# A change to a kernel

A Trainium2 kernel in raw Bass. Each change is traced through the code before it is run; then its result is given, and at the end why.

## The inputs

The reference program's inputs, by name, type and shape:

~~~text
x: float32 [128, 128, 384]
adj: bool [128, 128, 128]
L0_gnn_W: float32 [12, 384, 32]
L0_gnn_b: float32 [32]
L0_gnn_w_src: float32 [12, 32, 1]
L0_gnn_w_dst: float32 [12, 32, 1]
L0_gnn_H_w: float32 [384, 384]
L0_gnn_H_b: float32 [384]
L1_gnn_Wq: float32 [384, 384]
L1_gnn_bq: float32 [384]
L1_gnn_Wk: float32 [384, 384]
L1_gnn_bk: float32 [384]
L1_gnn_Wv: float32 [384, 384]
L1_gnn_bv: float32 [384]
L1_gnn_Wf: float32 [384, 384]
L1_gnn_bf: float32 [384]
~~~

## The kernel

This version passes the check below. Parts that the changes do not touch are left out, as marked.

~~~python
from contextlib import ExitStack
import concourse.bass as bass
from concourse import mybir
ALU = mybir.AluOpType
ACT = mybir.ActivationFunctionType
AX_X = mybir.AxisListType.X
F32 = mybir.dt.float32
BF16 = mybir.dt.bfloat16
F16 = mybir.dt.float16
I32 = mybir.dt.int32
RMAX = bass.bass_isa.ReduceOp.max
U8 = mybir.dt.uint8
P = 128
UNROLL = 4
EPS = 1e-5
MASKED0 = -999.0
NEG = -9e15
SLOPE = 0.2
PS = 1024.0
HS = 1024.0
W_TOP, V_TOP = 2.0 ** 13, 2.0 ** 5
W_H, W_G, W_Q, W_K, W_V, W_F, V0, V1, M_GB = range(9)
def program(nc, x, adj, W, b, w_src, w_dst, HwT, H_b, Wq, bq, Wk, bk, Wv, bv, Wf, bf, out):
    NB, N, D = x.shape
    E = b.shape[0]
    A = D // E
    HEADS = 6
    DH = D // HEADS
    KC = D // P
    HP = P // DH
    AB = 512 // N
    assert N == P and KC == 3 and A == 12 and E == 32 and HP == 2 and NB % UNROLL == 0
    SCALE = float(DH) ** -0.5
    with ExitStack() as ctx:
        def sb(name, shape, dt=F32):
            return ctx.enter_context(nc.sbuf_tensor(name, shape, dt))
        def sem(name):
            return ctx.enter_context(nc.semaphore(name))
# ... lines 39 to 46 left out
        fac = sb("fac", [P, 8])
        qkb = sb("qkb", [P, 2, KC])
        bvr = sb("bvr", [P, D])
        bfr = sb("bfr", [P, D])
        b0r = sb("b0r", [P, E])
# ... lines 52 to 54 left out
        sel_b = sb("sel_b", [96, P], BF16)
        hb = sb("hb", [96, D])
        hbp = sb("hbp", [96, D], BF16)
# ... lines 58 to 60 left out
        xin = sb("xin", [P, 4, D])
# ... lines 62 to 66 left out
        sg = sb("sg", [P, 2, D])
        hq = sb("hq", [P, 2, D])
        c0 = sb("c0", [P, 2, D])
        h0T = sb("h0T", [P, 2, 2, KC, N], F16)
        th = sb("th", [P, 2, D])
        ths = sb("ths", [P, 2, D])
        hp32 = sb("hp32", [P, 2, A, E])
        hp = sb("hp", [P, 2, 2, A, E + 1], F16)
        sd32 = sb("sd32", [P, 2 * A])
        sdn = sb("sdn", [P, 2, 3, 32], BF16)
        sdp = sb("sdp", [96, 2, N], BF16)
        u2 = sb("u2", [P, 2, A, N])
        lk = sb("lk", [P, 2, A, N])
        p0 = sb("p0", [P, 2, A, N])
        p0T = sb("p0T", [P, 2, 2, A, N], F16)
        mx0 = sb("mx0", [P, 2, A])
        rd0 = sb("rd0", [P, 2, A])
        feat = sb("feat", [P, 2, D])
        fneg = sb("fneg", [P, 2, D])
        fexp = sb("fexp", [P, 2, D])
        fg = sb("fg", [P, 2, D])
        eg = sb("eg", [P, 2, D])
        x1 = sb("x1", [P, 2, D])
        x1b = sb("x1b", [P, 2, D])
        h1 = sb("h1", [P, 2, D])
        h1T = sb("h1T", [P, 2, 2, KC, N], F16)
        qkT = sb("qkT", [P, 2, 2, KC, N])
        vp32 = sb("vp32", [P, 2, HEADS, DH])
        vp = sb("vp", [P, 2, 2, HEADS, DH + 1], F16)
        p1 = sb("p1", [P, 2, HP, KC, N])
        p1T = sb("p1T", [P, 2, 2, HP, KC, N], F16)
        mx1 = sb("mx1", [P, 2, HP, KC])
        mxn = sb("mxn", [P, 2, HP, KC])
        rd1 = sb("rd1", [P, 2, HEADS])
        cx = sb("cx", [P, 2, D])
        cxT = sb("cxT", [P, 2, 2, KC, N], F16)
        res = sb("res", [P, 2, D])
        bst = [sb(f"bst{i}", [P, 2, 6]) for i in range(2)]
        mv = [sb(f"mv{i}", [P, 2, 2]) for i in range(2)]
        ve = [sb(f"ve{i}", [P, 2, 1]) for i in range(2)]
        rstd = [sb(f"rstd{i}", [P, 2, 1]) for i in range(2)]
        nmr = [sb(f"nmr{i}", [P, 2, 1]) for i in range(2)]
        ps = ctx.enter_context(nc.psum_tensor("ps", [P, 8, 512], F32))
        def bank(i, n=N, k=KC):
            return ps[:, i, 0:k * n].rearrange("p (c n) -> p c n", n=n)
        B_H0T, B_GATE, B_H, B_SD, B_CTXT, B_OUT, B_PV1, B_PV0, B_H1T, B_V = 4, 4, 6, 3, 2, 0, 5, 5, 3, 7
        B_P1T, B_QK, B_P0T, B_SC = 0, 1, 4, 0
        Z_BANKS = (2, 3, 7)
        def w32(m):
            return (u2, p0, lk)[m // 2][:, m % 2, 0:KC * D // N, :].rearrange("p a n -> p (a n)").rearrange(
                "p (c n) -> p c n", n=D)
# ... lines 118 to 127 left out
        scales_done = sem("scales_done")
        weights_done = sem("weights_done")
        x_loaded = [sem(f"x_loaded{i}") for i in range(4)]
        adj_loaded = [sem(f"adj_loaded{i}") for i in range(4)]
        stored = [sem(f"stored{i}") for i in range(2)]
        names = """bn0_done aggr0_done ve0_done rstd0_done nmr0_done h0_done xh_done mask_done
            h0T_mm h0T_done H_mm th_done hp_done gate_mm tg_done ths_done sd32_done sdhi_done sdr1_done
            sdmid_done sdlo_done sdT_mm sd_done h0Th_done h1Th_done cxTh_done z_mm u2a_done u2_done lka_done lk_done mx0a_done mx0_done p0a_done p0_done
            p0Ta_mm p0T_mm p0Tah_done p0Th_done p0Ta_done p0T_done p1Th_done hph_done hpl_done vh_done vl_done pv0_mm rd0_done feat_done fneg_done fexp_done fg_done fc_done eg_done x1_done sg_done hq_done hg_done c0_done
            bn1_done aggr1_done ve1_done rstd1_done nmr1_done h1_done x1b_done h1T_mm h1T_done qk_mm qk_done
            v_mm v_done sc_mm mx1_done mxn_done p1_done p1T_mm p1T_done pv1_mm rd1_done cx_done cxT_mm cxT_done
            out_mm res_done""".split()
        s = {n: sem(n) for n in names}
        def after(eng, name, g):
            if not isinstance(g, int) or 0 <= g < NB:
                eng.wait_ge(s[name], g + 1)
        def steps(eng, body):
            def fixed(t):
                body(t, t % UNROLL, t // UNROLL, lambda k: 0 <= t - k < NB)
            for t in range(-1, 2 * UNROLL):
                fixed(t)
            with eng.Fori(2, NB // UNROLL - 1) as turn:
                for j in range(UNROLL):
                    body(turn * UNROLL + j, j, turn, lambda k: True)
            for t in range(NB - UNROLL, NB + 3):
                fixed(t)
        block = ctx.enter_context(nc.Block())
        @block.sync
        def _(sp):
            def load(g, slot):
                sp.dma_start(xin[:, slot, :], x[g]).then_inc(x_loaded[slot], 16)
                sp.dma_start(adj8[:, slot, :], adj[g]).then_inc(adj_loaded[slot], 16)
            def on_rows(v, rows):
                return v.rearrange("(o n) -> o n", o=1).to_broadcast([rows, v.shape[0]])
            load(0, 0)
            for n, (dst, src) in enumerate([
                    (w32(W_H), W), (w32(W_G), HwT), (w32(W_Q), Wq), (w32(W_K), Wk), (w32(W_V), Wv), (w32(W_F), Wf), (hb[:], on_rows(H_b, 96)), (b0r[:], on_rows(b, P)), (bvr[:], on_rows(bv, P)),
                    (w_ds[:, 0, :], on_rows(w_dst, P)), (w_ds[:, 1, :], on_rows(w_src, P)),
                    (qkb[:, 0, :], bq), (qkb[:, 1, :], bk), (bfr[:], on_rows(bf, P))]):
                sp.dma_start(dst, src).then_inc(w_loaded[n], 16)
            load(1, 1)
            def body(t, j, turn, live):
                if live(-2):
                    after(sp, "xh_done", t - 2)
                    after(sp, "mask_done", t - 2)
                    load(t + 2, (j + 2) % 4)
                if live(3):
                    after(sp, "res_done", t - 3)
                    sp.dma_start(out[t - 3], res[:, (j - 3) % 2, :]).then_inc(stored[(j - 3) % 2], 16)
            steps(sp, lambda t, j, turn, live: None if isinstance(t, int) and t < 0 else body(t, j, turn, live))
            for i in range(2):
                sp.wait_ge(stored[i], 16 * (NB // 2))
        @block.gpsimd
        def _(pool):
# ... lines 182 to 193 left out
            for r in range(3):
                for m, first in ((sel_d, 0), (one_s, A)):
# ... lines 196 to 198 left out
                    count += 1
                    pool.wait_ge(setup_pool, count)
                nc.gpsimd.affine_select(out=sel_b[:], in_=sel_b[:], compare_op=ALU.not_equal, fill=1.0,
                                        base=-32 * r, pattern=[[0, P]], channel_multiplier=1).then_inc(setup_pool, 1)
                count += 1
                pool.wait_ge(setup_pool, count)
            nc.gpsimd.memset(sdn[:], 0.0).then_inc(setup_pool, 1)
            pool.wait_ge(maxima_done, 1)
            nc.gpsimd.partition_all_reduce(wall[:], wmax[:], P, RMAX).then_inc(maxima_spread, 1)
            for n in (9, 10, 13):
                pool.wait_ge(w_loaded[n], 16)
            def body(t, j, turn, live):
                if live(1):
                    after(pool, "tg_done", t - 1)
                if live(0):
                    after(pool, "h0_done", t)
                    nc.gpsimd.tensor_tensor(xh[:, j % 2, :], xin[:, j, :], h0[:, j, :], ALU.add).then_inc(s["xh_done"], 1)
                if live(1):
                    g, i, k = t - 1, (j - 1) % 2, (j - 1) % 4
                    nc.gpsimd.tensor_scalar(sg[:, i, :], tg[:, i, :], 1.0, 0.5, ALU.add, ALU.mult).then_inc(s["sg_done"], 1)
                    nc.gpsimd.tensor_scalar(hq[:, i, :], h0[:, k, :], 1.0, 1.0, ALU.add, ALU.mult).then_inc(s["hq_done"], 1)
                    after(pool, "sg_done", g)
                    after(pool, "hq_done", g)
                    nc.gpsimd.tensor_tensor(hq[:, i, :], hq[:, i, :], sg[:, i, :], ALU.mult).then_inc(s["hg_done"], 1)
                    after(pool, "hg_done", g)
                    nc.gpsimd.tensor_tensor(c0[:, i, :], xh[:, i, :], hq[:, i, :], ALU.subtract).then_inc(s["c0_done"], 1)
                if live(2):
                    g, i = t - 2, (j - 2) % 2
                    after(pool, "ve1_done", g)
                    nc.gpsimd.tensor_tensor(rstd[1][:, i, :], ve[1][:, i, :], mhalf[:], ALU.pow).then_inc(s["rstd1_done"], 1)
                if live(0):
                    after(pool, "th_done", t)
                    after(pool, "sd32_done", t - 1)
                    nc.gpsimd.tensor_tensor(ths[:], th[:, j % 2, :].unsqueeze(1).to_broadcast([P, 2, D]), w_ds[:],
                                            ALU.mult).then_inc(s["ths_done"], 1)
                if live(-1):
                    g, i, k = t + 1, (j + 1) % 2, (j + 1) % 4
                    pool.wait_ge(adj_loaded[k], 16 * (turn + (1 if j == 3 else 0)) + 16)
                    after(pool, "sc_mm", g - 4)
                    after(pool, "ve0_done", g)
                    nc.gpsimd.tensor_tensor(rstd[0][:, i, :], ve[0][:, i, :], mhalf[:], ALU.pow).then_inc(s["rstd0_done"], 1)
                    nc.gpsimd.tensor_scalar(maskb[:, k, :], adj8[:, k, :], -1.0, -NEG, ALU.add,
                                            ALU.mult).then_inc(s["mask_done"], 1)
                if live(2):
                    g, i = t - 2, (j - 2) % 2
                    after(pool, "x1_done", g)
                    after(pool, "res_done", g - 2)
                    nc.gpsimd.tensor_tensor(x1b[:, i, :], x1[:, i, :], bfr[:], ALU.add).then_inc(s["x1b_done"], 1)
                if live(0):
                    after(pool, "hph_done", t)
                    nc.gpsimd.tensor_tensor(hp[:, j % 2, 1, :, 0:E], hp32[:, j % 2], hp[:, j % 2, 0, :, 0:E],
                                            ALU.subtract).then_inc(s["hpl_done"], 1)
                if live(2):
                    after(pool, "vh_done", t - 2)
                    nc.gpsimd.tensor_tensor(vp[:, j % 2, 1, :, 0:DH], vp32[:, j % 2], vp[:, j % 2, 0, :, 0:DH],
                                            ALU.subtract).then_inc(s["vl_done"], 1)
            steps(pool, body)
        @block.scalar
        def _(act):
            act.wait_ge(scales_done, 1)
            act.wait_ge(weights_done, 1)
            def body(t, j, turn, live):
                a, b_, c, d = t, t - 1, t - 2, t - 3
                i0, i1 = j % 2, (j + 1) % 2
                if live(2):
                    after(act, "fneg_done", c)
                    nc.scalar.activation(fexp[:, i0, :], fneg[:, i0, :], ACT.Exp).then_inc(s["fexp_done"], 1)
                if live(1):
                    after(act, "z_mm", b_)
                    after(act, "lk_done", b_ - 2)
                    after(act, "lka_done", b_ - 2)
                    nc.scalar.mul(u2[:, i1, 2 * AB:A, :], bank(Z_BANKS[2], k=AB), SLOPE).then_inc(s["u2_done"], 1)
                    nc.scalar.mul(u2[:, i1, 0:2 * AB, :],
                                  ps[:, Z_BANKS[0]:Z_BANKS[0] + 2, :].rearrange("p b (c n) -> p (b c) n", n=N),
                                  SLOPE).then_inc(s["u2a_done"], 1)
                if live(3):
                    after(act, "p1T_mm", d)
                    nc.scalar.mul(p1T[:, i1, 0], p1T_banks, PS).then_inc(s["p1Th_done"], 1)
                if live(0):
                    after(act, "H_mm", a)
                    after(act, "ths_done", a - 2)
                    nc.scalar.activation(th[:, i0, :], ps[:, B_H, 0:D], ACT.Tanh,
                                         scale=inv[:, W_H:W_H + 1]).then_inc(s["th_done"], 1)
                if live(2):
                    after(act, "nmr1_done", c)
                    after(act, "h1T_mm", c - 2)
                    nc.scalar.activation(h1[:, i0, :], x1[:, i0, :], ACT.Relu, bias=nmr[1][:, i0, :],
                                         scale=rstd[1][:, i0, :]).then_inc(s["h1_done"], 1)
                if live(0):
                    after(act, "gate_mm", a)
                    after(act, "sg_done", a - 2)
                    nc.scalar.activation(tg[:, i0, :], ps[:, B_GATE, 0:D], ACT.Tanh,
                                         scale=fac[:, W_G:W_G + 1]).then_inc(s["tg_done"], 1)
                if live(0):
                    after(act, "hp_done", a)
                    nc.scalar.copy(hp[:, i0, 0, :, 0:E], hp32[:, i0]).then_inc(s["hph_done"], 1)
                if live(2):
                    after(act, "h1T_mm", c)
                    nc.scalar.mul(h1T[:, i0, 0], bank(B_H1T), HS).then_inc(s["h1Th_done"], 1)
                if live(3):
                    after(act, "cxT_mm", d)
                    nc.scalar.copy(cxT[:, i1, 0], bank(B_CTXT)).then_inc(s["cxTh_done"], 1)
                if live(1):
                    after(act, "p0T_mm", b_ - 2)
                    for part, heads in heads_of.items():
                        after(act, f"mx0{part}_done", b_)
                        for h in range(heads.start, heads.stop):
                            last = nc.scalar.activation(p0[:, i1, h, :], lk[:, i1, h, :], ACT.Exp, bias=mx0[:, i1, h:h + 1])
                        last.then_inc(s[f"p0{part}_done"], 1)
                if live(-1):
                    after(act, "nmr0_done", t + 1)
                    after(act, "hq_done", t - 3)
                    after(act, "xh_done", t - 3)
                    nc.scalar.activation(h0[:, (j + 1) % 4, :], xin[:, (j + 1) % 4, :], ACT.Relu,
                                         bias=nmr[0][:, i1, :], scale=rstd[0][:, i1, :]).then_inc(s["h0_done"], 1)
                if live(0):
                    after(act, "sdT_mm", a)
                    after(act, "z_mm", a - 2)
                    nc.scalar.copy(sdp[:, i0, :], sdT_bank).then_inc(s["sd_done"], 1)
                if live(2):
                    after(act, "v_done", c)
                    nc.scalar.copy(vp[:, i0, 0, :, 0:DH], vp32[:, i0]).then_inc(s["vh_done"], 1)
                if live(1):
                    for part, heads in heads_of.items():
                        after(act, f"p0T{part}_mm", b_)
                        nc.scalar.mul(p0T[:, i1, 0, heads, :], p0T_banks[part], PS).then_inc(s[f"p0T{part}h_done"], 1)
                if live(2):
                    after(act, "mxn_done", c)
# ... lines 327 to 332 left out
                if live(-1):
                    after(act, "h0T_mm", t + 1)
                    nc.scalar.mul(h0T[:, i1, 0], bank(B_H0T), HS).then_inc(s["h0Th_done"], 1)
            steps(act, body)
        @block.vector
        def _(dve):
            count = 0
            def chain(instruction):
                nonlocal count
                count += 1
                instruction.then_inc(setup_dve, 1)
                dve.wait_ge(setup_dve, count)
# ... lines 345 to 383 left out
            def norm(k, src, g, i, between):
                nc.vector.bn_stats(bst[k][:, i, :], src).then_inc(s[f"bn{k}_done"], 1)
                after(dve, f"bn{k}_done", g)
                between()
                nc.vector.bn_aggr(mv[k][:, i, :], bst[k][:, i, :]).then_inc(s[f"aggr{k}_done"], 1)
                after(dve, f"aggr{k}_done", g)
                nc.vector.tensor_scalar(ve[k][:, i, :], mv[k][:, i, 1:2], EPS, None, ALU.add).then_inc(s[f"ve{k}_done"], 1)
            def norm_bias(k, g, i):
                after(dve, f"rstd{k}_done", g)
                nc.vector.scalar_tensor_tensor(nmr[k][:, i, :], mv[k][:, i, 0:1], -1.0, rstd[k][:, i, :],
                                               ALU.mult, ALU.mult).then_inc(s[f"nmr{k}_done"], 1)
            def low_part(name, low, source, scale, high, g):
                after(dve, f"{name}h_done", g)
                nc.vector.scalar_tensor_tensor(low, source, scale, high, ALU.mult,
                                               ALU.subtract).then_inc(s[f"{name}_done"], 1)
            pv1 = ps[:, B_PV1, 0:HEADS * (DH + 1)].rearrange("p (h e) -> p h e", e=DH + 1)
            def body(t, j, turn, live):
                a, b_, c, d = t, t - 1, t - 2, t - 3
                i0, i1 = j % 2, (j + 1) % 2
                if live(2):
                    pv = ps[:, B_PV0, 0:A * (E + 1)].rearrange("p (a e) -> p a e", e=E + 1)
                    after(dve, "pv0_mm", c)
                    nc.vector.reciprocal(rd0[:, i0, :], pv[:, :, E:E + 1]).then_inc(s["rd0_done"], 1)
                    after(dve, "rd0_done", c)
                    nc.vector.scalar_tensor_tensor(feat[:, i0, :].rearrange("p (a e) -> p a e", e=E), pv[:, :, 0:E],
                                                   inv[:, V0:V0 + 1], rd0[:, i0, :].unsqueeze(2).to_broadcast([P, A, E]),
                                                   ALU.mult, ALU.mult).then_inc(s["feat_done"], 1)
                    after(dve, "feat_done", c)
                    nc.vector.tensor_scalar(fneg[:, i0, :], feat[:, i0, :], 0.0, None, ALU.min).then_inc(s["fneg_done"], 1)
                if live(0):
                    low_part("h0T", h0T[:, i0, 1], bank(B_H0T), HS, h0T[:, i0, 0], a)
                if live(2):
                    after(dve, "c0_done", c)
                    nc.vector.scalar_tensor_tensor(fg[:, i0, :], feat[:, i0, :], 0.0, sg[:, i0, :], ALU.max,
                                                   ALU.mult).then_inc(s["fg_done"], 1)
                    after(dve, "fg_done", c)
                    nc.vector.tensor_tensor(fg[:, i0, :], fg[:, i0, :], c0[:, i0, :], ALU.add).then_inc(s["fc_done"], 1)
                    after(dve, "fexp_done", c)
                    nc.vector.tensor_tensor(eg[:, i0, :], fexp[:, i0, :], sg[:, i0, :], ALU.mult).then_inc(s["eg_done"], 1)
                    after(dve, "eg_done", c)
                    after(dve, "fc_done", c)
                    after(dve, "x1b_done", c - 2)
                    after(dve, "h1_done", c - 2)
                    nc.vector.tensor_tensor(x1[:, i0, :], eg[:, i0, :], fg[:, i0, :], ALU.add).then_inc(s["x1_done"], 1)
                def leaky_last():
                    if live(1):
                        after(dve, "u2_done", b_)
                        after(dve, "p0_done", b_ - 2)
                        nc.vector.scalar_tensor_tensor(lk[:, i1, 2 * AB:A, :], bank(Z_BANKS[2], k=AB), MASKED0,
                                                       u2[:, i1, 2 * AB:A, :], ALU.max, ALU.max).then_inc(s["lk_done"], 1)
                if live(2):
                    after(dve, "x1_done", c)
# ... lines 436 to 440 left out
                if live(1):
                    after(dve, "u2a_done", b_)
                    after(dve, "p0_done", b_ - 2)
                    nc.vector.scalar_tensor_tensor(
                        lk[:, i1, 0:2 * AB, :],
                        ps[:, Z_BANKS[0]:Z_BANKS[0] + 2, :].rearrange("p b (c n) -> p (b c) n", n=N), MASKED0,
                        u2[:, i1, 0:2 * AB, :], ALU.max, ALU.max).then_inc(s["lka_done"], 1)
                if live(2):
                    norm_bias(1, c, i0)
                def values():
                    if live(0):
                        after(dve, "th_done", a)
                        nc.vector.scalar_tensor_tensor(hp32[:, i0], ps[:, B_H, 0:D].rearrange("p (a e) -> p a e", e=E),
                                                       fac[:, W_H:W_H + 1], b0r[:].unsqueeze(1).to_broadcast([P, A, E]),
                                                       ALU.mult, ALU.add).then_inc(s["hp_done"], 1)
                if live(-1):
                    k = (j + 1) % 4
                    dve.wait_ge(x_loaded[k], 16 * (turn + (1 if j == 3 else 0)) + 16)
                    norm(0, xin[:, k, :], t + 1, i1, values)
                else:
                    values()
                if live(3):
                    after(dve, "pv1_mm", d)
                    nc.vector.reciprocal(rd1[:, i1, :], pv1[:, :, DH:DH + 1]).then_inc(s["rd1_done"], 1)
                    after(dve, "rd1_done", d)
                    nc.vector.tensor_tensor(cx[:, i1, :].rearrange("p (h e) -> p h e", e=DH), pv1[:, :, 0:DH],
                                            rd1[:, i1, :].unsqueeze(2).to_broadcast([P, HEADS, DH]),
                                            ALU.mult).then_inc(s["cx_done"], 1)
                if live(1):
                    after(dve, "lka_done", b_)
                    nc.vector.tensor_reduce(mx0[:, i1, 0:2 * AB], lk[:, i1, 0:2 * AB, :], AX_X, ALU.max,
                                            negate=True).then_inc(s["mx0a_done"], 1)
                if live(2):
                    low_part("h1T", h1T[:, i0, 1], bank(B_H1T), HS, h1T[:, i0, 0], c)
                if live(3):
                    low_part("cxT", cxT[:, i1, 1], bank(B_CTXT), 1.0, cxT[:, i1, 0], d)
                if live(1):
                    after(dve, "lk_done", b_)
                    nc.vector.tensor_reduce(mx0[:, i1, 2 * AB:A], lk[:, i1, 2 * AB:A, :], AX_X, ALU.max,
                                            negate=True).then_inc(s["mx0_done"], 1)
                if live(-1):
                    norm_bias(0, t + 1, i1)
                if live(0):
                    hi, mid, lo = (sdn[:, i0, r, 0:2 * A] for r in range(3))
                    after(dve, "ths_done", a)
                    nc.vector.tensor_reduce(sd32[:], ths[:].rearrange("p k (a e) -> p (k a) e", e=E), AX_X,
                                            ALU.add).then_inc(s["sd32_done"], 1)
                    after(dve, "sd32_done", a)
                    after(dve, "sdT_mm", a - 2)
# ... lines 490 to 493 left out
                    nc.vector.tensor_copy(mid, sd32[:]).then_inc(s["sdmid_done"], 1)
                    after(dve, "sdmid_done", a)
                    nc.vector.tensor_tensor(lo, sd32[:], mid, ALU.subtract).then_inc(s["sdlo_done"], 1)
                if live(2):
                    after(dve, "v_mm", c)
                    nc.vector.scalar_tensor_tensor(vp32[:, i0], ps[:, B_V, 0:D].rearrange("p (h e) -> p h e", e=DH),
                                                   fac[:, W_V:W_V + 1], bvr[:].rearrange("p (h e) -> p h e", e=DH),
                                                   ALU.mult, ALU.add).then_inc(s["v_done"], 1)
                if live(3):
                    after(dve, "out_mm", d)
                    after(dve, "x1b_done", d)
                    if not isinstance(d, int) or d >= 2:
                        dve.wait_ge(stored[i1], 32 * turn + 16 * ((j - 3) // 2))
                    nc.vector.scalar_tensor_tensor(res[:, i1, :], ps[:, B_OUT, 0:D], fac[:, W_F:W_F + 1], x1b[:, i1, :],
                                                   ALU.mult, ALU.add).then_inc(s["res_done"], 1)
                if live(2):
                    after(dve, "qk_mm", c)
                    nc.vector.scalar_tensor_tensor(qkT[:, i0, :, :, :],
                                                   ps[:, B_QK:B_QK + 2, 0:KC * N].rearrange("p b (c n) -> p b c n", n=N),
                                                   inv[:, W_Q:W_Q + 1], qkb[:].unsqueeze(3).to_broadcast([P, 2, KC, N]),
                                                   ALU.mult, ALU.add).then_inc(s["qk_done"], 1)
                if live(2):
                    scores = ps[:, B_SC:B_SC + 2, 0:KC * N].rearrange("p b (c n) -> p b c n", n=N)
                    after(dve, "sc_mm", c)
                    nc.vector.tensor_reduce(mx1[:, i0, :, :], scores, AX_X, ALU.max).then_inc(s["mx1_done"], 1)
                    after(dve, "mx1_done", c)
                    nc.vector.tensor_scalar(mxn[:, i0, :, :], mx1[:, i0, :, :], -SCALE, None, ALU.mult).then_inc(s["mxn_done"], 1)
                if live(1):
                    for part, heads in heads_of.items():
# ... lines 523 to 525 left out
        def _(pe):
# ... lines 527 to 529 left out
            def transposes(dst, src):
                for c in range(KC):
                    last = nc.tensor.transpose(dst[:, c, :], src[:, c * P:(c + 1) * P], ident[:])
                return last
            def values_of(dst, pT, v):
                mm(dst, pT[:, 0, :], v[:, 0, :], start=True, stop=False)
                mm(dst, pT[:, 0, :], v[:, 1, :], start=False, stop=False)
                return mm(dst, pT[:, 1, :], v[:, 0, :], start=False, stop=True)
            def project(dst, name, xT, w, g, start=True):
                after(pe, f"{name}h_done", g)
                for c in range(KC):
                    for n, part in enumerate((whi, wlo)):
                        mm(dst, xT[:, 0, c, :], part[:, w, c, :], start=(start and c == 0 and n == 0), stop=False)
                after(pe, f"{name}_done", g)
                for c in range(KC):
                    last = mm(dst, xT[:, 1, c, :], whi[:, w, c, :], start=False, stop=(c == KC - 1))
                return last
            def body(t, j, turn, live):
# ... lines 548 to 553 left out
                    last.then_inc(s["p1T_mm"], 1)
                if live(0):
                    project(ps[:, B_H, 0:D], "h0T", h0T[:, i0], W_H, a).then_inc(s["H_mm"], 1)
                if live(3):
                    after(pe, "p1T_done", d)
                    after(pe, "vl_done", d)
                    after(pe, "feat_done", c)
                    for h in range(HEADS):
                        last = values_of(ps[:, B_PV1, h * (DH + 1):(h + 1) * (DH + 1)],
                                         p1T[:, i1, :, h % 2, h // 2, :], vp[:, i1, :, h, :])
                    last.then_inc(s["pv1_mm"], 1)
                if live(0):
                    mm(ps[:, B_GATE, 0:D], sel_b[:], hbp[:], start=True, stop=False)
                    project(ps[:, B_GATE, 0:D], "h0T", h0T[:, i0], W_G, a, start=False).then_inc(s["gate_mm"], 1)
                if live(2):
                    after(pe, "h1_done", c)
                    after(pe, "lka_done", t - 1)
                    transposes(bank(B_H1T), h1[:, i0, :]).then_inc(s["h1T_mm"], 1)
                if live(3):
                    after(pe, "cx_done", d)
                    after(pe, "lka_done", t - 1)
                    transposes(bank(B_CTXT), cx[:, i1, :]).then_inc(s["cxT_mm"], 1)
                if live(2):
                    after(pe, "lk_done", t - 1)
                    project(ps[:, B_V, 0:D], "h1T", h1T[:, i0], W_V, c).then_inc(s["v_mm"], 1)
                if live(3):
                    project(ps[:, B_OUT, 0:D], "cxT", cxT[:, i1], W_F, d).then_inc(s["out_mm"], 1)
                if live(2):
                    for n, w in enumerate((W_Q, W_K)):
                        for m in range(KC):
# ... lines 584 to 586 left out
                                          h1T[:, i0, x, k, :], start=(n_ == 0),
                                          stop=(n_ == 3 * KC - 1))
                    last.then_inc(s["qk_mm"], 1)
                if live(0):
                    after(pe, "sdlo_done", a)
                    nc.tensor.transpose(sdT_bank, sdn[:, i0].rearrange("p r m -> p (r m)"), identb[:]).then_inc(s["sdT_mm"], 1)
                if live(1):
                    after(pe, "p0a_done", b_)
                    after(pe, "tg_done", a)
                    after(pe, "hp_done", a)
                    for h in range(A):
                        if h == 2 * AB:
                            after(pe, "p0_done", b_)
                        last = nc.tensor.transpose(bank(B_P0T + h // AB, k=AB)[:, h % AB, :], p0[:, i1, h, :], ident[:])
                        if h == 2 * AB - 1:
                            last.then_inc(s["p0Ta_mm"], 1)
                    last.then_inc(s["p0T_mm"], 1)
                if live(2):
                    after(pe, "res_done", t - 3)
                    after(pe, "qk_done", c)
                    mk = maskb[:, (j - 2) % 4, :].unsqueeze(1).to_broadcast([P, KC, N])
                    for n in range(HP):
# ... lines 609 to 614 left out
                if live(0):
                    after(pe, "sd_done", a)
                    after(pe, "mask_done", a)
                    after(pe, "v_done", t - 2)
                    mk = maskb[:, j, :].unsqueeze(1).to_broadcast([P, AB, N])
                    for n, z in enumerate(Z_BANKS):
                        zb = bank(z, k=AB)
# ... lines 622 to 626 left out
                if live(1):
                    after(pe, "p0Ta_done", b_)
                    after(pe, "hpl_done", b_)
                    for h in range(A):
                        if h == 2 * AB:
                            after(pe, "p0T_done", b_)
                        last = values_of(ps[:, B_PV0, h * (E + 1):(h + 1) * (E + 1)],
                                         p0T[:, i1, :, h, :], hp[:, i1, :, h, :])
                    last.then_inc(s["pv0_mm"], 1)
                if live(-1):
                    after(pe, "h0_done", t + 1)
# ... lines 638 to 641 left out
def kernel(x, adj, L0_gnn_W, L0_gnn_b, L0_gnn_w_src, L0_gnn_w_dst, L0_gnn_H_w, L0_gnn_H_b, L1_gnn_Wq, L1_gnn_bq,
# ... lines 643 to 647 left out
    def rows(w):
        return np.ascontiguousarray(np.asarray(w).reshape(3, 128, -1).transpose(1, 0, 2))
    def cols(v):
        return np.ascontiguousarray(np.asarray(v).reshape(3, 128).T)
    W = np.asarray(L0_gnn_W)
# ... lines 653 to 663 left out
    for name, v in arrays.items():
        drams[name] = nc.dram_tensor(f"in_{name}", v.shape, mb.dt.from_np(v.dtype), kind="ExternalInput").ap()
    shape = arrays["x"].shape
    out = nc.dram_tensor("out_x", shape, mb.dt.float32, kind="ExternalOutput").ap()
# ... lines 668 to 671 left out
~~~

## The check

Each version is built for the chip and then run in the instruction-level simulator with its race detector on. The run must end, and the outputs must be finite and agree with the reference within bounds. A version can fail by a data race, a semaphore race, a deadlock, NaN or inf, wrong values, a read of memory that it has not written, or a refusal by the build. The simulator fills memory that was never written with NaN and refuses most reads of bytes that still belong to an earlier tile. The race detector takes semaphore waits and drains, with what follows from them, as order. Queue order serves between TensorE's matmuls and transposes, except in the row-tile case below; on another engine it does not order a compute instruction's write after an earlier compute instruction's read, whatever the distance. It also counts as data races, when nothing orders them, two engines on one PSUM bank and 32-partition quadrant, reads included; two matmuls from different row tiles of one tiling mode into one bank and quadrant; and two Pool instructions in which different Q7 cores both read or both write the same 16 partitions, the cores being counted from each operand's start partition. A wait on an engine's compute instruction covers its earlier compute instructions. Most reads of SBUF or PSUM bytes last written under another tensor's name are refused, padding included.

## Change 1, to the kernel above

~~~diff
--- before.py
+++ after.py
@@ -70,6 +70,7 @@
         h0T = sb("h0T", [P, 2, 2, KC, N], F16)
         th = sb("th", [P, 2, D])
         ths = sb("ths", [P, 2, D])
+        hs = sb("hs", [P, 2, A, E])
         hp32 = sb("hp32", [P, 2, A, E])
         hp = sb("hp", [P, 2, 2, A, E + 1], F16)
         sd32 = sb("sd32", [P, 2 * A])
@@ -82,16 +83,16 @@
         mx0 = sb("mx0", [P, 2, A])
         rd0 = sb("rd0", [P, 2, A])
         feat = sb("feat", [P, 2, D])
-        fneg = sb("fneg", [P, 2, D])
+        fpos = sb("fpos", [P, 2, D])
         fexp = sb("fexp", [P, 2, D])
-        fg = sb("fg", [P, 2, D])
         eg = sb("eg", [P, 2, D])
         x1 = sb("x1", [P, 2, D])
         x1b = sb("x1b", [P, 2, D])
         h1 = sb("h1", [P, 2, D])
         h1T = sb("h1T", [P, 2, 2, KC, N], F16)
         qkT = sb("qkT", [P, 2, 2, KC, N])
-        vp32 = sb("vp32", [P, 2, HEADS, DH])
+        vs = sb("vs", [P, 2, D])
+        vp32 = sb("vp32", [P, 2, D])
         vp = sb("vp", [P, 2, 2, HEADS, DH + 1], F16)
         p1 = sb("p1", [P, 2, HP, KC, N])
         p1T = sb("p1T", [P, 2, 2, HP, KC, N], F16)
@@ -100,6 +101,7 @@
         rd1 = sb("rd1", [P, 2, HEADS])
         cx = sb("cx", [P, 2, D])
         cxT = sb("cxT", [P, 2, 2, KC, N], F16)
+        outs = sb("outs", [P, 2, D])
         res = sb("res", [P, 2, D])
         bst = [sb(f"bst{i}", [P, 2, 6]) for i in range(2)]
         mv = [sb(f"mv{i}", [P, 2, 2]) for i in range(2)]
@@ -109,7 +111,7 @@
         ps = ctx.enter_context(nc.psum_tensor("ps", [P, 8, 512], F32))
         def bank(i, n=N, k=KC):
             return ps[:, i, 0:k * n].rearrange("p (c n) -> p c n", n=n)
-        B_H0T, B_GATE, B_H, B_SD, B_CTXT, B_OUT, B_PV1, B_PV0, B_H1T, B_V = 4, 4, 6, 3, 2, 0, 5, 5, 3, 7
+        B_H0T, B_GATE, B_H, B_SD, B_CTXT, B_OUT, B_PV1, B_PV0, B_H1T, B_V = 4, 4, 6, 3, 4, 0, 5, 5, 3, 7
         B_P1T, B_QK, B_P0T, B_SC = 0, 1, 4, 0
         Z_BANKS = (2, 3, 7)
         def w32(m):
@@ -133,10 +135,10 @@
         names = """bn0_done aggr0_done ve0_done rstd0_done nmr0_done h0_done xh_done mask_done
             h0T_mm h0T_done H_mm th_done hp_done gate_mm tg_done ths_done sd32_done sdhi_done sdr1_done
             sdmid_done sdlo_done sdT_mm sd_done h0Th_done h1Th_done cxTh_done z_mm u2a_done u2_done lka_done lk_done mx0a_done mx0_done p0a_done p0_done
-            p0Ta_mm p0T_mm p0Tah_done p0Th_done p0Ta_done p0T_done p1Th_done hph_done hpl_done vh_done vl_done pv0_mm rd0_done feat_done fneg_done fexp_done fg_done fc_done eg_done x1_done sg_done hq_done hg_done c0_done
+            p0Ta_mm p0T_mm p0Tah_done p0Th_done p0Ta_done p0T_done p1Th_done hph_done hpl_done vh_done vl_done pv0_mm rd0_done feat_done fpos_done fexp_done elu_done eg_done x1_done sg_done hq_done hg_done c0_done
             bn1_done aggr1_done ve1_done rstd1_done nmr1_done h1_done x1b_done h1T_mm h1T_done qk_mm qk_done
             v_mm v_done sc_mm mx1_done mxn_done p1_done p1T_mm p1T_done pv1_mm rd1_done cx_done cxT_mm cxT_done
-            out_mm res_done""".split()
+            out_mm hs_done vs_done outs_done res_done""".split()
         s = {n: sem(n) for n in names}
         def after(eng, name, g):
             if not isinstance(g, int) or 0 <= g < NB:
@@ -207,6 +209,7 @@
             nc.gpsimd.partition_all_reduce(wall[:], wmax[:], P, RMAX).then_inc(maxima_spread, 1)
             for n in (9, 10, 13):
                 pool.wait_ge(w_loaded[n], 16)
+            pool.wait_ge(scales_done, 1)
             def body(t, j, turn, live):
                 if live(1):
                     after(pool, "tg_done", t - 1)
@@ -231,6 +234,10 @@
                     after(pool, "sd32_done", t - 1)
                     nc.gpsimd.tensor_tensor(ths[:], th[:, j % 2, :].unsqueeze(1).to_broadcast([P, 2, D]), w_ds[:],
                                             ALU.mult).then_inc(s["ths_done"], 1)
+                if live(0):
+                    after(pool, "hs_done", t)
+                    nc.gpsimd.tensor_tensor(hp32[:, j % 2], hs[:, j % 2], b0r[:].unsqueeze(1).to_broadcast([P, A, E]),
+                                            ALU.add).then_inc(s["hp_done"], 1)
                 if live(-1):
                     g, i, k = t + 1, (j + 1) % 2, (j + 1) % 4
                     pool.wait_ge(adj_loaded[k], 16 * (turn + (1 if j == 3 else 0)) + 16)
@@ -249,9 +256,20 @@
                     nc.gpsimd.tensor_tensor(hp[:, j % 2, 1, :, 0:E], hp32[:, j % 2], hp[:, j % 2, 0, :, 0:E],
                                             ALU.subtract).then_inc(s["hpl_done"], 1)
                 if live(2):
+                    after(pool, "vs_done", t - 2)
+                    nc.gpsimd.tensor_tensor(vp32[:, j % 2, :], vs[:, j % 2, :], bvr[:], ALU.add).then_inc(s["v_done"], 1)
+                if live(2):
                     after(pool, "vh_done", t - 2)
-                    nc.gpsimd.tensor_tensor(vp[:, j % 2, 1, :, 0:DH], vp32[:, j % 2], vp[:, j % 2, 0, :, 0:DH],
+                    nc.gpsimd.tensor_tensor(vp[:, j % 2, 1, :, 0:DH], vp32[:, j % 2, :].rearrange("p (h e) -> p h e", e=DH),
+                                            vp[:, j % 2, 0, :, 0:DH],
                                             ALU.subtract).then_inc(s["vl_done"], 1)
+                if live(3):
+                    after(pool, "x1b_done", t - 3)
+                    after(pool, "outs_done", t - 3)
+                    if not isinstance(t, int) or t - 3 >= 2:
+                        pool.wait_ge(stored[(j - 3) % 2], 32 * turn + 16 * ((j - 3) // 2))
+                    nc.gpsimd.tensor_tensor(res[:, (j - 3) % 2, :], outs[:, (j - 3) % 2, :], x1b[:, (j - 3) % 2, :],
+                                            ALU.add).then_inc(s["res_done"], 1)
             steps(pool, body)
         @block.scalar
         def _(act):
@@ -261,8 +279,8 @@
                 a, b_, c, d = t, t - 1, t - 2, t - 3
                 i0, i1 = j % 2, (j + 1) % 2
                 if live(2):
-                    after(act, "fneg_done", c)
-                    nc.scalar.activation(fexp[:, i0, :], fneg[:, i0, :], ACT.Exp).then_inc(s["fexp_done"], 1)
+                    after(act, "feat_done", c)
+                    nc.scalar.activation(fexp[:, i0, :], feat[:, i0, :], ACT.Exp).then_inc(s["fexp_done"], 1)
                 if live(1):
                     after(act, "z_mm", b_)
                     after(act, "lk_done", b_ - 2)
@@ -279,6 +297,9 @@
                     after(act, "ths_done", a - 2)
                     nc.scalar.activation(th[:, i0, :], ps[:, B_H, 0:D], ACT.Tanh,
                                          scale=inv[:, W_H:W_H + 1]).then_inc(s["th_done"], 1)
+                if live(0):
+                    nc.scalar.activation(hs[:, i0], ps[:, B_H, 0:D].rearrange("p (a e) -> p a e", e=E), ACT.Identity,
+                                         scale=fac[:, W_H:W_H + 1]).then_inc(s["hs_done"], 1)
                 if live(2):
                     after(act, "nmr1_done", c)
                     after(act, "h1T_mm", c - 2)
@@ -289,12 +310,12 @@
                     after(act, "sg_done", a - 2)
                     nc.scalar.activation(tg[:, i0, :], ps[:, B_GATE, 0:D], ACT.Tanh,
                                          scale=fac[:, W_G:W_G + 1]).then_inc(s["tg_done"], 1)
+                if live(2):
+                    after(act, "h1T_mm", c)
+                    nc.scalar.mul(h1T[:, i0, 0], bank(B_H1T), HS).then_inc(s["h1Th_done"], 1)
                 if live(0):
                     after(act, "hp_done", a)
                     nc.scalar.copy(hp[:, i0, 0, :, 0:E], hp32[:, i0]).then_inc(s["hph_done"], 1)
-                if live(2):
-                    after(act, "h1T_mm", c)
-                    nc.scalar.mul(h1T[:, i0, 0], bank(B_H1T), HS).then_inc(s["h1Th_done"], 1)
                 if live(3):
                     after(act, "cxT_mm", d)
                     nc.scalar.copy(cxT[:, i1, 0], bank(B_CTXT)).then_inc(s["cxTh_done"], 1)
@@ -305,6 +326,10 @@
                         for h in range(heads.start, heads.stop):
                             last = nc.scalar.activation(p0[:, i1, h, :], lk[:, i1, h, :], ACT.Exp, bias=mx0[:, i1, h:h + 1])
                         last.then_inc(s[f"p0{part}_done"], 1)
+                if live(2):
+                    after(act, "v_mm", c)
+                    nc.scalar.activation(vs[:, i0, :], ps[:, B_V, 0:D], ACT.Identity,
+                                         scale=fac[:, W_V:W_V + 1]).then_inc(s["vs_done"], 1)
                 if live(-1):
                     after(act, "nmr0_done", t + 1)
                     after(act, "hq_done", t - 3)
@@ -315,9 +340,13 @@
                     after(act, "sdT_mm", a)
                     after(act, "z_mm", a - 2)
                     nc.scalar.copy(sdp[:, i0, :], sdT_bank).then_inc(s["sd_done"], 1)
+                if live(3):
+                    after(act, "out_mm", d)
+                    nc.scalar.activation(outs[:, i1, :], ps[:, B_OUT, 0:D], ACT.Identity,
+                                         scale=fac[:, W_F:W_F + 1]).then_inc(s["outs_done"], 1)
                 if live(2):
                     after(act, "v_done", c)
-                    nc.scalar.copy(vp[:, i0, 0, :, 0:DH], vp32[:, i0]).then_inc(s["vh_done"], 1)
+                    nc.scalar.copy(vp[:, i0, 0, :, 0:DH], vp32[:, i0, :].rearrange("p (h e) -> p h e", e=DH)).then_inc(s["vh_done"], 1)
                 if live(1):
                     for part, heads in heads_of.items():
                         after(act, f"p0T{part}_mm", b_)
@@ -409,22 +438,20 @@
                                                    inv[:, V0:V0 + 1], rd0[:, i0, :].unsqueeze(2).to_broadcast([P, A, E]),
                                                    ALU.mult, ALU.mult).then_inc(s["feat_done"], 1)
                     after(dve, "feat_done", c)
-                    nc.vector.tensor_scalar(fneg[:, i0, :], feat[:, i0, :], 0.0, None, ALU.min).then_inc(s["fneg_done"], 1)
+                    nc.vector.tensor_scalar(fpos[:, i0, :], feat[:, i0, :], 0.0, None, ALU.max).then_inc(s["fpos_done"], 1)
                 if live(0):
                     low_part("h0T", h0T[:, i0, 1], bank(B_H0T), HS, h0T[:, i0, 0], a)
                 if live(2):
+                    after(dve, "fexp_done", c)
+                    nc.vector.scalar_tensor_tensor(eg[:, i0, :], fexp[:, i0, :], 1.0, fpos[:, i0, :], ALU.min,
+                                                   ALU.add).then_inc(s["elu_done"], 1)
+                    after(dve, "elu_done", c)
                     after(dve, "c0_done", c)
-                    nc.vector.scalar_tensor_tensor(fg[:, i0, :], feat[:, i0, :], 0.0, sg[:, i0, :], ALU.max,
-                                                   ALU.mult).then_inc(s["fg_done"], 1)
-                    after(dve, "fg_done", c)
-                    nc.vector.tensor_tensor(fg[:, i0, :], fg[:, i0, :], c0[:, i0, :], ALU.add).then_inc(s["fc_done"], 1)
-                    after(dve, "fexp_done", c)
-                    nc.vector.tensor_tensor(eg[:, i0, :], fexp[:, i0, :], sg[:, i0, :], ALU.mult).then_inc(s["eg_done"], 1)
+                    nc.vector.tensor_tensor(eg[:, i0, :], eg[:, i0, :], sg[:, i0, :], ALU.mult).then_inc(s["eg_done"], 1)
                     after(dve, "eg_done", c)
-                    after(dve, "fc_done", c)
                     after(dve, "x1b_done", c - 2)
                     after(dve, "h1_done", c - 2)
-                    nc.vector.tensor_tensor(x1[:, i0, :], eg[:, i0, :], fg[:, i0, :], ALU.add).then_inc(s["x1_done"], 1)
+                    nc.vector.tensor_tensor(x1[:, i0, :], eg[:, i0, :], c0[:, i0, :], ALU.add).then_inc(s["x1_done"], 1)
                 def leaky_last():
                     if live(1):
                         after(dve, "u2_done", b_)
@@ -447,18 +474,6 @@
                         u2[:, i1, 0:2 * AB, :], ALU.max, ALU.max).then_inc(s["lka_done"], 1)
                 if live(2):
                     norm_bias(1, c, i0)
-                def values():
-                    if live(0):
-                        after(dve, "th_done", a)
-                        nc.vector.scalar_tensor_tensor(hp32[:, i0], ps[:, B_H, 0:D].rearrange("p (a e) -> p a e", e=E),
-                                                       fac[:, W_H:W_H + 1], b0r[:].unsqueeze(1).to_broadcast([P, A, E]),
-                                                       ALU.mult, ALU.add).then_inc(s["hp_done"], 1)
-                if live(-1):
-                    k = (j + 1) % 4
-                    dve.wait_ge(x_loaded[k], 16 * (turn + (1 if j == 3 else 0)) + 16)
-                    norm(0, xin[:, k, :], t + 1, i1, values)
-                else:
-                    values()
                 if live(3):
                     after(dve, "pv1_mm", d)
                     nc.vector.reciprocal(rd1[:, i1, :], pv1[:, :, DH:DH + 1]).then_inc(s["rd1_done"], 1)
@@ -474,10 +489,17 @@
                     low_part("h1T", h1T[:, i0, 1], bank(B_H1T), HS, h1T[:, i0, 0], c)
                 if live(3):
                     low_part("cxT", cxT[:, i1, 1], bank(B_CTXT), 1.0, cxT[:, i1, 0], d)
-                if live(1):
-                    after(dve, "lk_done", b_)
-                    nc.vector.tensor_reduce(mx0[:, i1, 2 * AB:A], lk[:, i1, 2 * AB:A, :], AX_X, ALU.max,
-                                            negate=True).then_inc(s["mx0_done"], 1)
+                def maximum_last():
+                    if live(1):
+                        after(dve, "lk_done", b_)
+                        nc.vector.tensor_reduce(mx0[:, i1, 2 * AB:A], lk[:, i1, 2 * AB:A, :], AX_X, ALU.max,
+                                                negate=True).then_inc(s["mx0_done"], 1)
+                if live(-1):
+                    k = (j + 1) % 4
+                    dve.wait_ge(x_loaded[k], 16 * (turn + (1 if j == 3 else 0)) + 16)
+                    norm(0, xin[:, k, :], t + 1, i1, maximum_last)
+                else:
+                    maximum_last()
                 if live(-1):
                     norm_bias(0, t + 1, i1)
                 if live(0):
@@ -494,18 +516,6 @@
                     nc.vector.tensor_copy(mid, sd32[:]).then_inc(s["sdmid_done"], 1)
                     after(dve, "sdmid_done", a)
                     nc.vector.tensor_tensor(lo, sd32[:], mid, ALU.subtract).then_inc(s["sdlo_done"], 1)
-                if live(2):
-                    after(dve, "v_mm", c)
-                    nc.vector.scalar_tensor_tensor(vp32[:, i0], ps[:, B_V, 0:D].rearrange("p (h e) -> p h e", e=DH),
-                                                   fac[:, W_V:W_V + 1], bvr[:].rearrange("p (h e) -> p h e", e=DH),
-                                                   ALU.mult, ALU.add).then_inc(s["v_done"], 1)
-                if live(3):
-                    after(dve, "out_mm", d)
-                    after(dve, "x1b_done", d)
-                    if not isinstance(d, int) or d >= 2:
-                        dve.wait_ge(stored[i1], 32 * turn + 16 * ((j - 3) // 2))
-                    nc.vector.scalar_tensor_tensor(res[:, i1, :], ps[:, B_OUT, 0:D], fac[:, W_F:W_F + 1], x1b[:, i1, :],
-                                                   ALU.mult, ALU.add).then_inc(s["res_done"], 1)
                 if live(2):
                     after(dve, "qk_mm", c)
                     nc.vector.scalar_tensor_tensor(qkT[:, i0, :, :, :],
@@ -554,6 +564,9 @@
                     last.then_inc(s["p1T_mm"], 1)
                 if live(0):
                     project(ps[:, B_H, 0:D], "h0T", h0T[:, i0], W_H, a).then_inc(s["H_mm"], 1)
+                if live(0):
+                    mm(ps[:, B_GATE, 0:D], sel_b[:], hbp[:], start=True, stop=False)
+                    project(ps[:, B_GATE, 0:D], "h0T", h0T[:, i0], W_G, a, start=False).then_inc(s["gate_mm"], 1)
                 if live(3):
                     after(pe, "p1T_done", d)
                     after(pe, "vl_done", d)
@@ -562,22 +575,17 @@
                         last = values_of(ps[:, B_PV1, h * (DH + 1):(h + 1) * (DH + 1)],
                                          p1T[:, i1, :, h % 2, h // 2, :], vp[:, i1, :, h, :])
                     last.then_inc(s["pv1_mm"], 1)
-                if live(0):
-                    mm(ps[:, B_GATE, 0:D], sel_b[:], hbp[:], start=True, stop=False)
-                    project(ps[:, B_GATE, 0:D], "h0T", h0T[:, i0], W_G, a, start=False).then_inc(s["gate_mm"], 1)
                 if live(2):
                     after(pe, "h1_done", c)
                     after(pe, "lka_done", t - 1)
                     transposes(bank(B_H1T), h1[:, i0, :]).then_inc(s["h1T_mm"], 1)
-                if live(3):
-                    after(pe, "cx_done", d)
-                    after(pe, "lka_done", t - 1)
-                    transposes(bank(B_CTXT), cx[:, i1, :]).then_inc(s["cxT_mm"], 1)
                 if live(2):
                     after(pe, "lk_done", t - 1)
                     project(ps[:, B_V, 0:D], "h1T", h1T[:, i0], W_V, c).then_inc(s["v_mm"], 1)
                 if live(3):
-                    project(ps[:, B_OUT, 0:D], "cxT", cxT[:, i1], W_F, d).then_inc(s["out_mm"], 1)
+                    after(pe, "cx_done", d)
+                    after(pe, "tg_done", t)
+                    transposes(bank(B_CTXT), cx[:, i1, :]).then_inc(s["cxT_mm"], 1)
                 if live(2):
                     for n, w in enumerate((W_Q, W_K)):
                         for m in range(KC):
@@ -587,13 +595,14 @@
                                           h1T[:, i0, x, k, :], start=(n_ == 0),
                                           stop=(n_ == 3 * KC - 1))
                     last.then_inc(s["qk_mm"], 1)
+                if live(3):
+                    project(ps[:, B_OUT, 0:D], "cxT", cxT[:, i1], W_F, d).then_inc(s["out_mm"], 1)
                 if live(0):
                     after(pe, "sdlo_done", a)
                     nc.tensor.transpose(sdT_bank, sdn[:, i0].rearrange("p r m -> p (r m)"), identb[:]).then_inc(s["sdT_mm"], 1)
                 if live(1):
                     after(pe, "p0a_done", b_)
-                    after(pe, "tg_done", a)
-                    after(pe, "hp_done", a)
+                    after(pe, "hs_done", a)
                     for h in range(A):
                         if h == 2 * AB:
                             after(pe, "p0_done", b_)
@@ -602,7 +611,7 @@
                             last.then_inc(s["p0Ta_mm"], 1)
                     last.then_inc(s["p0T_mm"], 1)
                 if live(2):
-                    after(pe, "res_done", t - 3)
+                    after(pe, "outs_done", t - 3)
                     after(pe, "qk_done", c)
                     mk = maskb[:, (j - 2) % 4, :].unsqueeze(1).to_broadcast([P, KC, N])
                     for n in range(HP):
@@ -615,7 +624,7 @@
                 if live(0):
                     after(pe, "sd_done", a)
                     after(pe, "mask_done", a)
-                    after(pe, "v_done", t - 2)
+                    after(pe, "vs_done", t - 2)
                     mk = maskb[:, j, :].unsqueeze(1).to_broadcast([P, AB, N])
                     for n, z in enumerate(Z_BANKS):
                         zb = bank(z, k=AB)
~~~

### Trace

1. The diff, hunk by hunk.
- Buffers: `hs`, `vs`, `outs` added; `fneg` becomes `fpos`; `fg` removed; `vp32` becomes `[P, 2, D]`.
- `B_CTXT` moves from bank 2 to bank 4, shared with `B_H0T`, `B_GATE`, `B_P0T`.
- Semaphores: `fpos_done`, `elu_done`, `hs_done`, `vs_done`, `outs_done` added; `fneg_done`, `fg_done`, `fc_done` removed.
- Pool: new wait on `scales_done`; Pool now writes `hp32`, `vp32`, `res`.
- ACT: Exp reads `feat`; new Identity reads of banks 6, 7, 0 into `hs`, `vs`, `outs`; the `h1T` copy moves ahead of the `hp` copy.
- DVE: ELU rewritten through `fpos` and `eg`; the `values`, `vp32` and `res` blocks go; `norm(0, ...)` moves down around `maximum_last`.
- PE: gate matmuls move up; the `cxT` transposes follow the V projection and wait on `tg_done`; the output projection follows QK; three waits are renamed to `hs_done`, `outs_done`, `vs_done`.

2. Legality and space. The three new Pool adds have SBUF operands only, all starting at partition 0, so each Q7 core keeps its own 16 partitions. The PSUM reads are on ACT. Buffers change by +3 −1 of 3072 bytes per partition, a net 6 KiB. The total cannot be formed, since allocations are left out.

3. Values of the new ELU. Before: `(exp(min(f,0)) + max(f,0))*sg + c0`. After: `(min(exp(f), 1) + max(f,0))*sg + c0`. These agree because Exp is monotone. An inf in `fexp` needs `feat` above about 88; the inputs are not given, so this stays a remote possibility.

4. `fpos`: who orders its read? The writer is `tensor_scalar(fpos[:, i0, :], ...).then_inc(s["fpos_done"], 1)`, and no printed line waits on `fpos_done`. The reader is `scalar_tensor_tensor(eg..., fexp, 1.0, fpos[:, i0, :], ...)`. Waits between the two:
- `h0Th_done` for `a`, in `low_part`: incremented by ACT at the end of step t−1, behind no wait that reaches `fpos` of step t.
- `fexp_done` for `c`: the Exp now waits on `feat_done`, the DVE instruction before the `fpos` write. A wait covers earlier instructions, so it reaches `feat`, not `fpos`.

The old `fneg` was covered through `fneg_done`, then Exp, then `fexp_done`; that chain is gone. At t=2, c=0, i0=0, the queue holds the `fpos[:,0]` write, the `h0T` low part, then the `eg` read. At t=NB and NB+1 `live(0)` is false and the read follows the write directly. The Trainium skill, page "VectorE: DVE Perf Modes", states that the drain after a DVE op does not make a same-engine read-after-write safe. It adds that one intervening op removed the staleness in measurement, which does not help those last two steps. No semaphore orders this pair on any trip: a data race, first at t=2.

5. Bank 0: output projection after QK. `B_OUT = 0`, and `B_QK = 1` covers banks 1 and 2, so they are disjoint. The previous reader of bank 0 is the `p1T` evacuation of step t, and PE has `after(pe, "p1T_done", d)` earlier in the step. The next writer is the scores, behind `outs_done` for t−3. At t=2 that index is −1 and no output projection exists. Closed by those two waits.

6. Bank 2: QK overwrites Z scores. The wait `lka_done` for t−1 left the `cxT` block, but the `h1T` block keeps it under `live(2)`, and QK is also `live(2)`. `lka` follows `u2a_done`, so ACT's read is covered too.

7. Bank 4: `cxT` transposes against the gate read. `after(pe, "tg_done", t)` orders them for t<NB. At t=NB and later no gate exists. The earlier content there is `p0T` of step t−1, whose low parts PE awaited through `p0Ta_done` before `pv0`. The next writer, the `p0T` transposes, follows `project(..., "cxT", ...)`, which waits `cxTh_done` and `cxT_done`. At t=1 and 2 `live(3)` is false and `tg_done` for t is no longer awaited by name before the `p0T` transposes. There `p0a_done` for b_ comes later on ACT than the `tg` Tanh of the same step and covers it. The gate's start matmul `mm(ps[:, B_GATE...], sel_b, hbp)` follows the H projection's wait on `h0T_done`, so bank 4 is free of readers.

8. Banks 6 and 7. `hs` reads bank 6 right after `th` on ACT, behind `H_mm`; the `p0T` transposes wait `hs_done`. `vs` reads bank 7 behind `v_mm`; the Z matmuls wait `vs_done` for t−2. Both hold.

9. Reuse of the new SBUF buffers.
- `hs[:, i0]` at t against Pool's read at t−2: ACT waited `hp_done` for t−2 before its `hp` copy.
- `vs` likewise through `v_done`.
- `hp32` and `vp32`, rewritten by Pool at t after Pool's own `hpl` and `vl` reads at t−2: `sg_done` for t−1, awaited in step t (or the later Pool waits `x1b_done`), names a later Pool instruction. At t=NB+1 `live(1)` is false, but `x1b_done` for t−4, awaited in step t−1, is too early in step t−2 to cover `vl`. There `vs_done` for c follows `v_mm`, which follows PE's `vl_done` for t−3 only; slot reuse needs c−2 = t−4, which that covers.
- `outs[:, i1]` at t against Pool's `res` read at t−2: ACT waits `hp_done` for t, later on Pool. At t=NB+2 the read was at step NB; ACT waited `v_done` in step NB+1, later on Pool. Covered.
- `res` against the store: at t=5, j=1, turn=1, `32 + 16*(-1) = 16` on `stored[0]`, the store of graph 0; at t=7, `stored[0]` ≥ 32. Correct.
- `feat` rewrite against ACT's Exp two graphs back: DVE waited `fexp_done`.

10. Setup. `b0r` and `bvr` (loads 7 and 8) are now read by Pool behind `scales_done`. Whether that covers them lies in lines 345 to 383, which are left out.

11. Can the waits form a cycle? In step t, ACT runs `th`, `hs`, `h1`, `tg`, `h1Th`, then `hph`, which waits Pool's `hp_done`. Pool before that needs `ve1_done`, `th_done`, `hs_done`, all earlier. `cxTh` needs `cxT_mm`, which needs `tg_done` and `h1Th`, both issued earlier. DVE's `cxT` low part then precedes `mx0`, `ve0`, Pool's `rstd0`, `nmr0` and ACT's `h0`. Pool's `v_done` needs `vs`, which ACT issues before `h0`. `outs` needs `out_mm`, but ACT first waits `sdT_mm`, which PE issues after it with only `sdlo_done` in front. `vh` follows `v_done`, and Pool's `res` comes last. PE's `vl_done` for d comes from the prior step. The printed waits form no cycle.

12. Weighing. The bank moves and new buffers close on printed waits. The unordered write and read of `fpos` in step 4 is present on every schedule from t=2. The space total, the setup cover of `b0r` and `bvr`, and an Exp overflow are only possibilities. The forecast is a data race on `fpos`.

Verdict before the run: it fails with a data race (chance of passing: 7 in 100).

### Result

The version failed with a data race.

~~~text
RaceCondition: Single-core race (core 0)
READ(fpos) without proper synchronization with prior op WRITE(fpos) which is DVE instruction #79, but this READ is only synchronized with DVE instructions through #78.
Prior Instruction I-2109 : DVE TensorScalarPtr wait:S[feat_done]>=1 out=[dt.float32@fpos_set:[[768, 128], [1, 384]]] in=[dt.float32@feat_set:[[768, 128], [1, 384]], 0] op0=AluOpType.max reverse0=False op1=AluOpType.bypass reverse1=False apply_transpose=False is_tensor_scalar_addr=False is_scalar_tensor_tensor=False is_tensor_tensor_scan=False negate_second_output=False  update:S[fpos_done]++1
Current Instruction I-2113 : DVE TensorScalarPtr wait:S[fexp_done]>=1 out=[dt.float32@eg_set:[[768, 128], [1, 384]]] in=[dt.float32@fexp_set:[[768, 128], [1, 384]], 1, dt.float32@fpos_set:[[768, 128], [1, 384]]] op0=AluOpType.min reverse0=False op1=AluOpType.add reverse1=False apply_transpose=False is_tensor_scalar_addr=False is_scalar_tensor_tensor=True is_tensor_tensor_scan=False negate_second_output=False  update:S[elu_done]++1
~~~

## Trying a fix

Step 4 of the trace found this fault. The message's write is DVE instruction #79, which updates `fpos_done`; the reader I-2113 waits only on `fexp_done`, which brings order through #78, the `feat` write. A repair can wait on `fpos_done` for `c` before the `eg` instruction.

~~~diff
--- before.py
+++ after.py
@@ -444,4 +444,5 @@
                 if live(2):
                     after(dve, "fexp_done", c)
+                    after(dve, "fpos_done", c)
                     nc.vector.scalar_tensor_tensor(eg[:, i0, :], fexp[:, i0, :], 1.0, fpos[:, i0, :], ALU.min,
                                                    ALU.add).then_inc(s["elu_done"], 1)
~~~

The wait names the `fpos` write's own semaphore, incremented once per graph and earlier in the same DVE queue, so the read is ordered on every trip and no cycle can form. No buffer or bank changes. The remaining risk is a second fault that this one hid: buffer reuse across Pool and ACT, the cover of `b0r` and `bvr` during setup, or a bank shared by two engines. Those closed on printed waits as far as they can be traced. Chance of passing: 77 in 100.

The patched version passed the check.

The pass confirms that the wait orders the `fpos` read and that no second fault was behind it; the patched version was not run on a chip. It cures the fault and gives up no part of the change. A wait on `fpos_done` before ACT's Exp would also serve. The forecast's "closed on printed waits" is false for `b0r` and `bvr`: their cover rests on lines 345 to 383, left out.

## Why change 1 failed

The rule comes from the check: on the DVE only waits and drains, with what follows from them, order a read after a write, and a wait covers only the awaited instruction and earlier ones. Before the change, `fneg` was read only by ACT, behind `fneg_done`, and from that branch the DVE read only ACT's `fexp`.

For the chip, the Trainium skill, page "VectorE: DVE Perf Modes", states that a DVE read right after a DVE write can see stale data. The `fexp_done` wait likely delays the read past the write, though nothing guarantees it.

The trace in hindsight. Step 4 decided it, and the run bore it out.

Step 9's aside on `hp32` and `vp32`, "(or the later Pool waits `x1b_done`)", is false as a cover: the wait in step t comes after both writes, and the wait in step t−1 names an add issued before the `hpl` and `vl` reads. Its `sg_done` cover holds, as does what it gives for t=NB+1. On `outs`, "ACT waits `hp_done` for t" holds only for t<NB; t=NB and t=NB+1 went unchecked, and are closed in turn by `hp_done` for NB−1 and by `v_done` for NB−2.

Step 7 errs at t=NB+2: no `p0T` is written in step NB+1, so bank 4 holds that step's `cxT` transposes, whose readers PE awaited through `cxTh_done` and `cxT_done` in `project`.

Steps 2 and 10 rested on left-out lines. The patched version passes, which settles space, `b0r`/`bvr` cover, Exp overflow and deadlock for the simulator.

To carry over. When a change moves a wait to an earlier producer or makes an engine read its own fresh output, list each new semaphore and find the line that waits on it. One that is incremented and never awaited, like `fpos_done`, calls for checking whether any later wait reaches that write.
